# A change to a kernel

A Trainium2 kernel in raw Bass. Each change is traced through the code before it is run; then its result is given, and at the end why.

## The inputs

From the reference program:

~~~python
kernel_name = 'mk_prb_d4_jaxref_r8_2ae51d'
~~~

The reference program's inputs, by name, type and shape:

~~~text
L0_attn_x: float32 [16, 256, 128]
L0_attn_log_A: float32 [128, 64]
L0_attn_B_param: float32 [128, 64]
L0_attn_C_param: float32 [128, 64]
L0_attn_D_param: float32 [128]
L0_attn_log_dt: float32 [128]
L0_attn_ln_gamma: float32 [128]
L0_attn_ln_beta: float32 [128]
L0_attn_W_out: float32 [128, 128]
L0_attn_b_out: float32 [128]
L0_ffn_ln_scale: float32 [128]
L0_ffn_ln_bias: float32 [128]
L0_ffn_gate_w: float32 [8, 128]
L0_ffn_Wg: float32 [8, 128, 256]
L0_ffn_Wu: float32 [8, 128, 256]
L0_ffn_Wd: float32 [8, 256, 128]
L0_ffn_sWg: float32 [128, 256]
L0_ffn_sWu: float32 [128, 256]
L0_ffn_sWd: float32 [256, 128]
L1_attn_Wq: float32 [128, 128]
L1_attn_Wk: float32 [128, 128]
L1_attn_Wv: float32 [128, 128]
L1_attn_Wo: float32 [128, 128]
L1_attn_bo: float32 [128]
L1_ffn_w_gate: int32 [384, 128]
L1_ffn_w_up: int32 [384, 128]
L1_ffn_w_down: int32 [128, 384]
L2_attn_Wq: float32 [128, 128]
L2_attn_bq: float32 [128]
L2_attn_Wk: float32 [128, 128]
L2_attn_bk: float32 [128]
L2_attn_Wv: float32 [128, 128]
L2_attn_bv: float32 [128]
L2_attn_Wo: float32 [128, 128]
L2_attn_bo: float32 [128]
L2_ffn_w1_w: float32 [512, 128]
L2_ffn_w1_s: float32 [512]
L2_ffn_w2_w: float32 [512, 128]
L2_ffn_w2_s: float32 [512]
L2_ffn_h1_w: float32 [512, 512]
L2_ffn_h1_s: float32 [512]
L2_ffn_h2_w: float32 [512, 512]
L2_ffn_h2_s: float32 [512]
L2_ffn_w3_w: float32 [128, 512]
L2_ffn_w3_s: float32 [128]
L3_attn_Wq: float32 [128, 128]
L3_attn_Wk: float32 [128, 128]
L3_attn_Wv: float32 [128, 128]
L3_attn_Wo: float32 [128, 128]
L3_ffn_cn_w1: float32 [128, 128]
L3_ffn_cn_b1: float32 [128]
L3_ffn_cn_w2: float32 [128, 64]
L3_ffn_cn_b2: float32 [64]
L3_ffn_cn_w3: float32 [64, 32]
L3_ffn_cn_b3: float32 [32]
L3_ffn_cn_w4: float32 [32, 1]
L3_ffn_cn_b4: float32 [1]
L3_ffn_gc_w1: float32 [128, 64]
L3_ffn_gc_b1: float32 [64]
L3_ffn_gc_w2: float32 [64, 32]
L3_ffn_gc_b2: float32 [32]
L3_ffn_gc_w3: float32 [32, 1]
L3_ffn_gc_b3: float32 [1]
L3_ffn_adaptive_range: float32 [1]
~~~

## The kernel

This version passes the check below. Parts that the changes do not touch are left out, as marked.

~~~python
from contextlib import ExitStack
import concourse.bass as bass
from concourse import mybir
F32 = mybir.dt.float32
F16 = mybir.dt.float16
I32 = mybir.dt.int32
ALU = mybir.AluOpType
ACT = mybir.ActivationFunctionType
AX = mybir.AxisListType
P = 128
BATCH, SEQ, DM = 16, 256, 128
TILES = BATCH * SEQ // P
CHUNK = 512
NCH = BATCH * SEQ // CHUNK
TPC = CHUNK // P
NST = 64
NE = 8
INTER = 256
IT = INTER // P
# ... lines 20 to 25 stand in the diff
def spread(ap, dims):
    return bass.AP(tensor=ap.tensor, offset=ap.offset, ap=[list(ap.ap[0])] + dims)
class Program:
    def __init__(self, nc, ctx, dram, out):
        self.nc, self.ctx, self.dram, self.out = nc, ctx, dram, out
        self.stage_sems = ExitStack()
        self.used = []
    def sem(self, name):
        s = self.stage_sems.enter_context(self.nc.semaphore(name))
        self.used.append(s)
        return s
# ... lines 37 to 44 left out
        self.retired = []
    def sb(self, name, shape, dt=F32, ctx=None):
# ... lines 47 to 53 stand in the diff
    with nc.Block() as block:
        @block.gpsimd
        def _(pool):
            for count, name in enumerate(split):
                pool.tensor_copy(k.w_hi[name][:], k.w[name][:]).then_inc(hi_made, 1)
            for count, name in enumerate(split):
                pool.wait_ge(hi_made, count + 1)
                pool.tensor_tensor(k.w_lo[name][:], k.w[name][:], k.w_hi[name][:], ALU.subtract)
# ... lines 62 to 69 stand in the diff
            for t in range(TILES):
                if t >= 8:
                    dve.wait_ge(turned, t - 7)
                dve.tensor_scalar(z[:, t % 8, :], k.x[:, t, :], mv[:, t, 0:1], rstd[:, t:t + 1],
# ... lines 74 to 80 stand in the diff
                act.activation(k.xT[:, c * CHUNK:(c + 1) * CHUNK], k.ps[:, c % 2, :], ACT.Copy).then_inc(copied, 1)
        @block.tensor
        def _(pe):
            for t in range(TILES):
# ... lines 85 to 87 left out
                pe.transpose(k.ps[:, t // 4 % 2, t % 4 * P:t % 4 * P + P], z[:, t % 8, :], k.ident[:]).then_inc(turned, 1)
# ... lines 89 to 91 left out
QT = TILES // XQ
PAIRS, N_EX = (NE + 1) * IT, NE + 1
# ... lines 94 to 99 stand in the diff
    k.w_hi, k.w_lo = {}, {}
    k.late0 = [late for layer, late in k.late.items() if 0 < layer < UPTO]
    sb = lambda name, shape, dt=F32: k.sb(name, shape, dt, ctx=ctx)
    shared = sb("gate_up_then_toeplitz", [P, 2 * (NE + 1) * INTER])
    wg = {n: shared[:, m * (NE + 1) * INTER:(m + 1) * (NE + 1) * INTER].rearrange("p (e i) -> p e i", i=INTER)
          for m, n in enumerate("gu")}
    w_hi = {n: sb(f"w_hi_{n}", [P, NE + 1, INTER], F16) for n in "gu"}
    w_lo = {n: sb(f"w_lo_{n}", [P, NE + 1, INTER], F16) for n in "gu"}
    wd = sb("w_Wd", [P, NE + 1, IT, DM])
    w_out, gate = sb("w_W_out", [P, DM]), sb("w_gate", [P, NE])
    ffn_scale, ffn_bias, log_dt = (sb(f"w_{n}", [P, 1]) for n in ("ffn_scale", "ffn_bias", "log_dt"))
    gamma, beta, b_out = (sb(f"w_{n}", [P, DM]) for n in ("gamma", "beta", "b_out"))
    log_A, B, C = (sb(f"w_{n}", [P, NST]) for n in ("log_A", "B", "C"))
# ... lines 113 to 116 left out
    dt, ea, nr, cb = sb("ssm_dt", [P, 1]), sb("ssm_ea", [P, NST]), sb("ssm_nr", [P, NST]), sb("ssm_cb", [P, NST])
    rate_T = sb("ssm_rate_T", [P, 2, P // 2])
    powers = sb("ssm_powers", [P, 2, P // 2, KD])
    kn = sb("ssm_k", [P, 2, SEQ])
# ... lines 121 to 127 stand in the diff
    red, inv = sb("gate_red", [P, TILES]), sb("gate_inv", [P, TILES])
    weight = sb("gate_weight", [P, TILES, NE])
    toe = shared[:, 0:2 * CH * SEQ].rearrange("p (m c t) -> p m c t", m=2, c=CH)
    ysb = sb("conv_ysb", [P, 2, 2, SEQ])
    yc = sb("conv_chunk", [P, 2, CHUNK])
    sg, h = sb("ex_sg", [P, 2, CHUNK]), sb("ex_h_sb", [P, 3, IT, CHUNK])
# ... lines 134 to 140 stand in the diff
    v2_done, std2_done, s2_done = k.sem("second_v"), k.sem("second_s"), k.sem("second_r")
    ea_done, step = k.sem("ssm_pre"), k.sem("ssm_step")
    rate_mm, rate_copied, arg_ready, exp_done = k.sem("ssm_rate_mm"), k.sem("ssm_rate"), k.sem("ssm_arg"), k.sem("ssm_exp")
    factors_ready, k_mm, k_copied = k.sem("ssm_factors"), k.sem("ssm_mm"), k.sem("ssm_k_copied")
    k_stored, zero_set, rows_set = k.sem("ssm_stored"), k.sem("ssm_zeroed"), k.sem("stacked_rows_set")
    prepared, logits_done = k.sem("gate_prepared"), k.sem("gate_logits")
    chain, exped = k.sem("gate_chain"), k.sem("gate_exp")
    x_plus, w_hi_done, w_lo_done = k.sem("x_plus"), k.sem("w_hi"), k.sem("w_lo")
# ... lines 149 to 152 left out
    yc_in, o_mm, o_added = [k.sem(f"out_in{m}") for m in range(2)], k.sem("out_mm"), k.sem("out_added")
    gate_mm, up_mm, sg_ready, h_ready = k.sem("ex_gate"), k.sem("ex_up"), k.sem("ex_silu"), k.sem("ex_h")
# ... lines 155 to 160 stand in the diff
    KB = (KERNEL, LOGITS)
    rates = k.ps[:, KERNEL, SEQ:SEQ + P].rearrange("p (s c) -> p s c", s=2)
# ... lines 163 to 168 left out
    with nc.Block() as block:
        @block.sync
        def _(sp):
            xs = d["L0_attn_x"].rearrange("b (h p) d -> p (b h) d", p=P)
            def column(dst, src, sem):
                sp.dma_start(dst[:], src.rearrange("(p a) -> p a", a=1)).then_inc(sem, 16)
            def everywhere(dst, src, sem):
                sp.dma_start(dst[:], bass.AP(tensor=src.tensor, offset=src.offset, ap=[[0, P], [1, DM]])).then_inc(sem, 16)
# ... lines 177 to 196 stand in the diff
            for e in range(NE):
                sp.dma_start(wd[:, e], d["L0_ffn_Wd"][e].rearrange("(t p) d -> p t d", p=P)).then_inc(wd_in, 16)
            sp.dma_start(wd[:, NE], d["L0_ffn_sWd"].rearrange("(t p) d -> p t d", p=P)).then_inc(wd_in, 16)
            sp.dma_start(w_out[:], d["W_outT"]).then_inc(wout_in, 16)
            sp.wait_ge(zero_set, 1)
            sp.dma_start(k.kpad[:, SEQ:KPAD], zero[:]).then_inc(k_stored, 16)
            sp.wait_ge(k_copied, 2)
            for j in range(4):
# ... lines 205 to 210 stand in the diff
                src = bass.AP(tensor=k.kpad.tensor, offset=s * CH * KPAD, ap=[[1, P], [KPAD, CH], [1, SEQ]])
                sp.dma_start(toe[:, s % 2], src).then_inc(t_in[s % 2], 16)
            def store_y(s):
                sp.wait_ge(y_copied, s + 1)
                for j in range(4):
                    sp.dma_start(yv[s, j], ysb[32 * j:32 * j + BATCH, s % 2]).then_inc(y_stored[s % 2], 16)
            toeplitz(0)
            toeplitz(1)
            for s in range(STEPS):
# ... lines 220 to 241 stand in the diff
            sp.wait_ge(rows_set, 96)
        @block.gpsimd
        def _(pool):
            pool.memset(k.ident[:], 0.0).then_inc(const, 1)
# ... lines 246 to 249 left out
            pool.iota(order_i[:], pattern=[[-1, NE]], base=NE, channel_multiplier=0).then_inc(const, 1)
            pool.wait_ge(const, 5)
            for m in (k.ident, k.ident16):
                pool.affine_select(out=m[:], in_=m[:], compare_op=ALU.not_equal, fill=1.0, base=0,
                                   pattern=[[-1, P]], channel_multiplier=1).then_inc(ident_made, 1)
# ... lines 255 to 262 stand in the diff
            pool.wait_ge(const, 8)
            pool.affine_select(out=k.mask_qk[:], in_=k.mask_qk[:], compare_op=ALU.is_ge, fill=MASKED,
                               base=0, pattern=[[0, 4], [-1, P]], channel_multiplier=1)
            def split_x(c):
                at = slice(c * CHUNK, (c + 1) * CHUNK)
                pool.wait_ge(xT_ready, c + 1)
# ... lines 269 to 288 left out
            for c in range(1, NCH):
                residual(c)
                if c + 1 < NCH:
                    split_x(c + 1)
        @block.scalar
        def _(act):
# ... lines 295 to 300 stand in the diff
                act.activation(std[:, q * QT:q * QT + QT], mv[:, q * QT:q * QT + QT, 1], ACT.Sqrt,
                               bias=k.eps[:, 0:1]).then_inc(std_done, 1)
# ... lines 303 to 318 stand in the diff
            act.activation(pr[:], pr[:], ACT.Exp).then_inc(exped, 1)
            act.wait_ge(arg_ready, 2)
            act.activation(powers[:], powers[:], ACT.Exp).then_inc(exp_done, 1)
            for n in range(NCH * PAIRS):
                act.wait_ge(gate_mm, n + 1)
# ... lines 324 to 353 stand in the diff
                for c in range(64):
                    j, c4 = c % 4, c // 4
                    for half in range(2):
                        at = slice(64 * half, 64 * half + 64)
# ... lines 358 to 363 stand in the diff
                        row = (half * 4 + j) * KD
                        ins = pe.matmul(o, at_zero[:], d_row[:, row:row + KD], start=False, stop=True,
                                        skip_group_check=True)
                ins.then_inc(k_mm, 1)
            def product(bank, n, e, it, c):
                at = slice(c * CHUNK, (c + 1) * CHUNK)
                hi, lo = (part[n][:, e, it * P:it * P + P] for part in (w_hi, w_lo))
# ... lines 371 to 408 left out
            def project_out(c):
# ... lines 410 to 414 left out
                for t in range(TPC):
                    ins = pe.matmul(k.ps[:, CB[c % 2], t * P:t * P + P], yc[:, c % 2, t * P:t * P + P], w_out[:],
                                    start=True, stop=True)
                ins.then_inc(o_mm, 1)
# ... lines 419 to 428 stand in the diff
                    convolve(conv_step(ge))
                if out_chunk(ge) is not None:
                    if out_chunk(ge) == 0:
                        pe.wait_ge(wout_in, 16)
# ... lines 433 to 435 left out
        def _(dve):
            dve.memset(k.ps[:], 0.0)
            def statistics(q):
# ... lines 439 to 442 left out
                for t in range(q * QT, q * QT + QT):
                    dve.bn_aggr(mv[:, t, :], st[:, t, :]).then_inc(aggr_done, 1)
            def normalize(q):
                dve.wait_ge(std_done, q + 1)
                dve.reciprocal(rstd[:, q * QT:q * QT + QT], std[:, q * QT:q * QT + QT]).then_inc(rstd_done, 1)
                dve.wait_ge(rstd_done, q + 1)
# ... lines 449 to 475 stand in the diff
                n_chain += 1
                ins.then_inc(chain, 1)
                dve.wait_ge(chain, n_chain)
            def rows(a):
                return a[:].unsqueeze(2).to_broadcast([P, TILES, NE])
# ... lines 481 to 564 left out
            stats_at = {max((c + 1) * N_EX + 2, WOUT_AT + 2 + c): c for c in range(NCH - 1)}
            def next_statistics(c):
# ... lines 567 to 573 stand in the diff
                if ge == 0:
                    kernel_factors()
# ... lines 576 to 581 stand in the diff
                    second_norm(ge - 2)
                if ge >= 2 and (ge - 2) % N_EX == 0:
                    dve.wait_ge(x_plus, 2 * ((ge - 2) // N_EX) + 2)
# ... lines 585 to 593 left out
            add(NCH * N_EX - 2, NCH * N_EX)
# ... lines 595 to 606 stand in the diff
        self.kbl = [k.sb(f"{tag}_kbl{m}", [P, NG, 4, SEQ], F16, ctx=ctx) for m in range(2)]
        self.va = [k.sb(f"{tag}_va{m}", [P, 2, HEADS, 32], ctx=ctx) for m in range(2)]
    def load_scores(self, sp, b, m):
        src = self.qs[sl(b, 1)].rearrange("b (g c) r t -> (b c r) g t", g=NG)
        k_src = self.ks[sl(b, 1)].rearrange("b (g c) r t -> (b c r) g t", g=NG)
# ... lines 612 to 642 stand in the diff
            def project(c):
                xc = k.xT[:, c * CHUNK:(c + 1) * CHUNK]
                pe.wait_ge(xT_ready, c + 1)
                for n, (bank, w) in enumerate(((Q_B[c % 2], wq), (K_B[c % 2], wk))):
# ... lines 647 to 655 left out
            for c in range(NCH):
                if c >= 2:
                    pe.wait_ge(xT_ready, c - 1)
                for t in range(c * TPC, c * TPC + TPC):
                    pe.wait_ge(z_ready, t + 1)
                    pe.transpose(k.ps[:, T_B[c % 2], t % TPC * P:t % TPC * P + P], z_of(t), k.ident[:]).then_inc(turned, 1)
                if c:
                    project(c - 1)
# ... lines 664 to 670 stand in the diff
                    act.wait_ge(qk_mm, c * 2 + n + 1)
                    if c >= HB:
                        act.wait_ge(stored[c % HB], c // HB * 96)
                    act.activation(hi[:, c % HB, n, :], k.ps[:, bank, :], ACT.Copy).then_inc(hi_done, 1)
                act.wait_ge(v_mm, c + 1)
                act.activation(k.v[:, c * TPC:c * TPC + TPC, :], k.ps[:, V_B[c % 2], :].rearrange("p (t c) -> p t c", c=P),
                               ACT.Copy).then_inc(v_done, 1)
            for c in range(NCH):
                act.wait_ge(turned, c * TPC + TPC)
                act.activation(k.xT[:, c * CHUNK:(c + 1) * CHUNK], k.ps[:, T_B[c % 2], :], ACT.Copy).then_inc(xT_ready, 1)
                if c:
                    evacuate(c - 1)
# ... lines 683 to 690 stand in the diff
            def normalize(c):
                for t in range(c * TPC, c * TPC + TPC):
                    if z_out is None and t >= 8:
                        dve.wait_ge(turned, t - 7)
                    dve.tensor_scalar(z_of(t), k.x[:, t, :], mv[:, t, 0:1], rstd[:, t:t + 1],
                                      ALU.subtract, ALU.mult).then_inc(z_ready, 1)
            def low_parts(c):
                for n, bank in enumerate((Q_B[c % 2], K_B[c % 2])):
                    dve.wait_ge(hi_done, c * 2 + n + 1)
                    if c >= HB:
                        dve.wait_ge(stored[c % HB], c // HB * 96)
                    dve.tensor_tensor(lo[:, c % HB, n, :], k.ps[:, bank, :], hi[:, c % HB, n, :],
                                      ALU.subtract).then_inc(lo_done, 1)
            for c in range(NCH):
# ... lines 705 to 729 stand in the diff
    scale = 1.0 / float(HD) ** 0.5
    BLK = [(0, 0), (1, 0), (1, 1)]
    s_in, v_set, blk_set = at.s_in, at.v_set, at.blk_set
    qst, kst, qbl, kbl, va = at.qst, at.kst, at.qbl, at.kbl, at.va
# ... lines 734 to 741 left out
    back_copied, o_mm, x_added = k.sem(f"{tag}_bc"), k.sem(f"{tag}_o"), k.sem(f"{tag}_xa")
    S_B, T_B, PV_B, CT_B, MISC_B = (0, 1), (2, 3), (4, 5), 6, 7
    with ExitStack() as st, nc.Block() as block:
# ... lines 745 to 755 left out
        def steps(engine, step):
# ... lines 757 to 760 left out
            with engine.Fori(0, BATCH // 2 - 2) as j:
                step((j + 2, 0), (j + 1, 1), (j + 1, 0), (j, 1))
                step((j + 2, 1), (j + 2, 0), (j + 1, 1), (j + 1, 0))
            for s in range(BATCH, BATCH + 3):
# ... lines 765 to 770 stand in the diff
                at.load_scores(sp, b, m)
# ... lines 772 to 782 left out
            def step(new, mid, old, done):
# ... lines 784 to 794 left out
        def _(pool):
# ... lines 796 to 811 left out
            def step(new, mid, old, done):
# ... lines 813 to 847 left out
            def values(batch, g):
                h, m = batch
                pe.wait_ge(p_ready, 2 + b_of(batch) * 12 + g * 3 + 3)
                pe.wait_ge(p_masked, b_of(batch) * 8 + g * 2 + 2)
                pe.wait_ge(cx_ready, b_of(batch) * NG + g + 1)
                for j in range(4):
                    o = k.ps[32 * j:32 * j + 32, PV_B[g % 2], 0:SEQ]
                    pe.matmul(o, va[m][:, 0, 4 * g + j, :], p0[:, g, j, :], start=True, stop=False)
                    ins = pe.matmul(o[:, P:SEQ], va[m][:, 1, 4 * g + j, :], p1[:, g, j, :], start=False, stop=True)
                ins.then_inc(pv_mm, 1)
# ... lines 858 to 921 left out
        def _(act):
            act.sem_inc(p_ready, 2)
            act.sem_inc(back_copied, 1)
            def step(new, mid, old, done):
# ... lines 926 to 931 left out
                for g in range(NG):
# ... lines 933 to 937 left out
                    if old is not None:
                        b = b_of(old)
                        for n, (qt, kt) in enumerate(BLK):
# ... lines 941 to 943 left out
                            dst = p0[:, g, :, qt * P:qt * P + P] if kt == 0 else p1[:, g, :, :]
# ... lines 945 to 948 left out
        def _(dve):
# ... lines 950 to 978 left out
            def step(new, mid, old, done):
# ... lines 980 to 995 left out
                if done is not None:
# ... lines 997 to 1001 left out
                    dve.tensor_tensor(xs, xs, k.ps[:, CT_B, 0:SEQ].rearrange("p (t c) -> p t c", c=P),
                                      ALU.add).then_inc(x_added, 1)
# ... lines 1004 to 1006 left out
def ffn1(k):
# ... lines 1008 to 1014 stand in the diff
        wg, wu = k.sb("f1_wg", [P, HID1], ctx=st), k.sb("f1_wu", [P, HID1], ctx=st)
# ... lines 1016 to 1061 left out
        def _(dve):
# ... lines 1063 to 1071 left out
            def down(c):
                i = c[0] * 2 + c[1]
                dve.wait_ge(down_mm, i + 1)
                xs = k.x[:, sl(i * TPC, TPC), :]
                dve.tensor_tensor(xs, xs, k.ps[:, 6 + c[1], :].rearrange("p (t c) -> p t c", c=P),
# ... lines 1077 to 1083 stand in the diff
WIN = 3
def layer2_body(k):
    nc, w = k.nc, k.w
    prep = k.sem("l2_prep")
    q_mm, copied, pj_ready, s_mm = k.sem("w_qkv"), k.sem("w_copied"), k.sem("w_pj"), k.sem("w_s")
    m_cp, mx_step, d_ready, e_ready = k.sem("w_m"), k.sem("w_mx"), k.sem("w_d"), k.sem("w_e")
    tail_step, y_ready = k.sem("w_tail"), k.sem("w_y")
    a_mm, sg_ready, h_ready = k.sem("f2_a"), k.sem("f2_sg"), k.sem("f2_h")
    b_mm, g1_done, c_mm, g2_done = k.sem("f2_b"), k.sem("f2_g1"), k.sem("f2_c"), k.sem("f2_g2")
    d_mm, x_added = k.sem("f2_d"), k.sem("f2_x")
    OUT_B, W_B = 4, (5, 6, 7)
    scale = 1.0 / float(HD) ** 0.5
    MXS, TLS = 2, 10
    with ExitStack() as st, nc.Block() as block:
        h1 = k.sb("f2_h1", [P, KT2, CHUNK], ctx=st)
        h2 = k.sb("f2_h2", [P, KT2, CHUNK], ctx=st)
# ... lines 1100 to 1130 left out
        def _(pe):
# ... lines 1132 to 1136 left out
            with pe.Fori(0, NCH // 2) as pair:
                for i in (pair * 2, pair * 2 + 1):
                    at = sl(i * CHUNK, CHUNK)
                    def product(bank, name, t):
                        hi, lo = (part[name][:, t * P:t * P + P] for part in (k.w_hi, k.w_lo))
# ... lines 1142 to 1218 left out
        def _(dve):
# ... lines 1220 to 1225 left out
            with dve.Fori(0, NCH // 2) as pair:
                for i in (pair * 2, pair * 2 + 1):
# ... lines 1228 to 1265 left out
                    dve.wait_ge(d_mm, 1 + i + 1)
                    xs = k.x[:, sl(i * TPC, TPC), :]
                    dve.tensor_tensor(xs, xs, k.ps[:, OUT_B, :].rearrange("p (t c) -> p t c", c=P),
                                      ALU.add).then_inc(x_added, 1)
                    dve.wait_ge(x_added, 1 + i + 1)
                    for t in range(TPC):
                        dve.bn_stats(k.st[:, sl(i * TPC + t, 1), :], k.x[:, sl(i * TPC + t, 1), :])
def layer2_weights(k, c, weight, everywhere, column):
    d = k.dram
    for n in "qkvo":
        weight(c, "a2" + n, [P, DM], d[f"a2{n}T"])
    for n in "qkv":
        column(c, "a2b" + n, d["L2_attn_b" + n])
# ... lines 1279 to 1292 left out
        for part, name in ((k.w_hi, "hi"), (k.w_lo, "lo")):
# ... lines 1294 to 1340 left out
def coupling(k, beta, z):
    nc, w = k.nc, k.w
    G = range(GROUPS)
# ... lines 1344 to 1347 left out
    factor, turned = [k.sem(f"c_factor{g}") for g in G], [k.sem(f"c_twisted{g}") for g in G]
    out_ready, x_plus = [k.sem(f"c_out{g}") for g in G], [k.sem(f"c_xplus{g}") for g in G]
    x_final, stored = k.sem("c_x_final"), k.sem("out_stored")
    HT = GT // 2
    LAST = CYCLES - 1
    with ExitStack() as st, nc.Block() as block:
# ... lines 1354 to 1478 left out
        def _(sp):
            dst = k.out.rearrange("b (h p) d -> p (b h) d", p=P)
# ... lines 1481 to 1497 left out
def layer3(k):
    w, beta = k.w, k.beta
    loads_arrived(k, 3)
    with ExitStack() as c:
        z = k.sb("xn_tok3", [P, TILES, DM], ctx=c)
# ... lines 1503 to 1509 stand in the diff
UPTO = 99
def loads_arrived(k, layer):
    arrived, loads = k.late[layer]
# ... lines 1513 to 1524 left out
def layer1(k):
    loads_arrived(k, 1)
    w = k.w
# ... lines 1528 to 1534 stand in the diff
    with ExitStack() as ctx:
        k = Program(nc, ctx, dram, out)
        k.ps = ctx.enter_context(nc.psum_tensor("banks", [P, 8, 512], F32))
        k.x = k.sb("x_res", [P, TILES, DM])
        k.xT = k.sb("xnT", [P, BATCH * SEQ])
# ... lines 1540 to 1545 stand in the diff
        k.yT = nc.dram_tensor("conv_out", (DM, BATCH, SEQ), F32).ap()
        k.stacked = {tag: tuple(nc.dram_tensor(f"{tag}_{n}_stacked", (BATCH, P, ROWS, SEQ), F16).ap() for n in "qk")
# ... lines 1548 to 1552 left out
        def column(c, name, src):
            weight(c, name, [P, 1], src.rearrange("(p a) -> p a", a=1))
# ... lines 1555 to 1557 left out
        for layer, declare in ((1, lambda: layer1_weights(k, ctx, weight, everywhere)),
# ... lines 1559 to 1561 left out
            k.late[layer] = (ctx.enter_context(nc.semaphore(f"weights{layer}_arrived")), k.loads)
# ... lines 1563 to 1617 left out
~~~

## The check

Each version is built for the chip and then run in the instruction-level simulator with its race detector on. The run must end, and the outputs must be finite and agree with the reference within bounds. A version can fail by a data race, a semaphore race, a deadlock, NaN or inf, wrong values, a read of memory that it has not written, or a refusal by the build. The simulator fills memory that was never written with NaN and refuses most reads of bytes that still belong to an earlier tile.

## Change 1, to the kernel above

~~~diff
--- before.py
+++ after.py
@@ -20,6 +20,7 @@
 HEADS, HD = 16, 8
 NG = 4
 EPS = 1e-5
+ZEROS = 1024
 MASKED = -60000.0
 def sl(i, n):
     return bass.ds(i, n)
@@ -47,7 +48,7 @@
         return (ctx or self.ctx).enter_context(self.nc.sbuf_tensor(name, shape, dt))
 def norm(k, tag, split):
     nc = k.nc
-    aggr_done, std_done = k.sem(f"{tag}_aggr"), k.sem(f"{tag}_std")
+    std_done = k.sem(f"{tag}_std")
     rstd_done, z_ready, turned = k.sem(f"{tag}_rstd"), k.sem(f"{tag}_z"), k.sem(f"{tag}_turned")
     copied, hi_made = k.sem(f"{tag}_copied"), k.sem(f"{tag}_weights_hi")
     mv, std, rstd, z = k.mv, k.std, k.rstd, k.z8
@@ -62,8 +63,6 @@
             k.clear_retired(pool)
         @block.vector
         def _(dve):
-            for t in range(TILES):
-                dve.bn_aggr(mv[:, t, :], k.st[:, t, :]).then_inc(aggr_done, 1)
             dve.wait_ge(std_done, 1)
             dve.reciprocal(rstd[:], std[:]).then_inc(rstd_done, 1)
             dve.wait_ge(rstd_done, 1)
@@ -74,7 +73,6 @@
                                   ALU.subtract, ALU.mult).then_inc(z_ready, 1)
         @block.scalar
         def _(act):
-            act.wait_ge(aggr_done, TILES)
             act.activation(std[:], mv[:, :, 1], ACT.Sqrt, bias=k.eps[:, 0:1]).then_inc(std_done, 1)
             for c in range(NCH):
                 act.wait_ge(turned, 4 * c + 4)
@@ -94,6 +92,7 @@
 CH = 8
 STEPS = DM // CH
 CONV_AT, WOUT_AT = 8, 30
+E_FIRST = 3
 KD = 16
 def layer0(k, ctx):
     nc, d = k.nc, k.dram
@@ -121,7 +120,7 @@
     d_row, at_zero = sb("ssm_d_row", [1, P]), sb("ssm_at_zero", [1, KD])
     u = [k.w[n][:].rearrange("p k o -> p (k o)").rearrange("p (b d) -> p b d", d=DM) for n in ("h1", "h2")]
     zero = sb("ssm_zero", [P, P])
-    row_const = sb("stacked_rows", [P, 2, SEQ], F16)
+    ones16 = sb("ones16", [HEADS, SEQ], F16)
     v2, std2, s2 = sb("second_var", [P, TILES]), sb("second_std", [P, TILES]), sb("second_rstd", [P, TILES])
     gs, bias = sb("gate_scaled", [P, NE]), sb("gate_bias", [P, P])
     pr, first, second, tmp = (sb(f"gate_{n}", [P, TILES, NE]) for n in ("p", "first", "second", "tmp"))
@@ -134,7 +133,8 @@
     st, mv, std, rstd = k.st, k.mv, k.std, k.rstd
     x_in = [k.sem(f"x_arrived{q}") for q in range(XQ)]
     ssm_in, gate_in, ln_in = k.sem("ssm_weights_in"), k.sem("gate_weights_in"), k.sem("ln_weights_in")
-    gu_in, wd_in, wout_in = k.sem("gate_up_in"), k.sem("down_in"), k.sem("w_out_in")
+    gu_in = [k.sem(f"gate_up_in{m}") for m in range(2)]
+    wd_in, wout_in, rate_in, row_in = k.sem("down_in"), k.sem("w_out_in"), k.sem("ssm_rate_in"), k.sem("ssm_row_in")
     const, ident_made = k.sem("constants"), k.sem("ident_made")
     stats_done, aggr_done, std_done = k.sem("n0_stats"), k.sem("n0_aggr"), k.sem("n0_std")
     rstd_done, z_ready, turned, xT_ready = k.sem("n0_rstd"), k.sem("n0_z"), k.sem("n0_turned"), k.sem("n0_xT")
@@ -155,6 +155,7 @@
     down_mm, acc_done = k.sem("ex_down"), k.sem("ex_acc")
     GB, UB, OB, CB = (0, 1), (2, 3), (4, 5), (6, 7)
     LOGITS, KERNEL = 6, 7
+    PARTS = (slice(0, E_FIRST), slice(E_FIRST, N_EX))
     lg = k.ps[:, LOGITS, 0:TILES * NE].rearrange("p (t e) -> p t e", e=NE)
     lb = k.ps[:, LOGITS, TILES * NE:TILES * NE + NE]
     yv = k.yT.rearrange("(s g j) b t -> s j b g t", g=2, j=4)
@@ -177,20 +178,24 @@
             def load_x(q):
                 sp.dma_start(k.x[:, q * QT:q * QT + QT, :], xs[:, q * QT:q * QT + QT, :]).then_inc(x_in[q], 16)
             load_x(0)
+            column(log_dt, d["L0_attn_log_dt"], rate_in)
+            sp.dma_start(log_A[:], d["L0_attn_log_A"]).then_inc(rate_in, 16)
             load_x(1)
-            column(log_dt, d["L0_attn_log_dt"], ssm_in)
-            sp.dma_start(log_A[:], d["L0_attn_log_A"]).then_inc(ssm_in, 16)
+            sp.dma_start(gate[:], d["gate_wT"]).then_inc(gate_in, 16)
+            column(ffn_scale, d["L0_ffn_ln_scale"], gate_in)
+            column(ffn_bias, d["L0_ffn_ln_bias"], gate_in)
             load_x(2)
             sp.dma_start(B[:], d["L0_attn_B_param"]).then_inc(ssm_in, 16)
             sp.dma_start(C[:], d["L0_attn_C_param"]).then_inc(ssm_in, 16)
             load_x(3)
-            sp.dma_start(d_row[:], d["D_row"].rearrange("(a p) -> a p", a=1)).then_inc(ssm_in, 16)
-            sp.dma_start(gate[:], d["gate_wT"]).then_inc(gate_in, 16)
-            column(ffn_scale, d["L0_ffn_ln_scale"], gate_in)
-            column(ffn_bias, d["L0_ffn_ln_bias"], gate_in)
             for n in "gu":
-                sp.dma_start(wg[n][:, 0:NE, :], d["L0_ffn_W" + n].rearrange("e p i -> p e i")).then_inc(gu_in, 16)
-                sp.dma_start(wg[n][:, NE, :], d["L0_ffn_sW" + n]).then_inc(gu_in, 16)
+                sp.dma_start(wg[n][:, 0:E_FIRST, :],
+                             d["L0_ffn_W" + n][0:E_FIRST].rearrange("e p i -> p e i")).then_inc(gu_in[0], 16)
+            for n in "gu":
+                sp.dma_start(wg[n][:, E_FIRST:NE, :],
+                             d["L0_ffn_W" + n][E_FIRST:NE].rearrange("e p i -> p e i")).then_inc(gu_in[1], 16)
+                sp.dma_start(wg[n][:, NE, :], d["L0_ffn_sW" + n]).then_inc(gu_in[1], 16)
+            sp.dma_start(d_row[:], d["D_row"].rearrange("(a p) -> a p", a=1)).then_inc(row_in, 16)
             everywhere(gamma, d["L0_attn_ln_gamma"], ln_in)
             everywhere(beta, d["L0_attn_ln_beta"], ln_in)
             everywhere(b_out, d["L0_attn_b_out"], ln_in)
@@ -205,6 +210,7 @@
                 dst = bass.AP(tensor=k.kpad.tensor, offset=j * KPAD, ap=[[KD, KD], [4 * KPAD, 2 * KD], [1, KD]])
                 sp.dma_start(dst, kn[32 * j:32 * j + KD].rearrange("p h (c b) -> p (h c) b", b=KD)).then_inc(k_stored, 16)
             sp.wait_ge(k_stored, 80)
+            sp.wait_ge(w_lo_done, 4)
             def toeplitz(s):
                 if s >= 2:
                     sp.wait_ge(c_mm, s - 1)
@@ -220,22 +226,22 @@
                 if s + 2 < STEPS:
                     toeplitz(s + 2)
                 store_y(s)
-            for arrived, weights in k.late0:
-                for dst, from_dram in weights:
-                    sp.dma_start(dst, from_dram).then_inc(arrived, 16)
             for m in range(2):
                 sp.wait_ge(y_stored[m], STEPS // 2 * 64)
-            sp.wait_ge(zero_set, 2)
-            zeros = row_const[:, 0, :].unsqueeze(1).to_broadcast([P, BATCH, SEQ])
-            ones = row_const[0:HEADS, 1, :].unsqueeze(1).to_broadcast([HEADS, BATCH, SEQ])
-            for stacks in k.stacked.values():
-                for dst in stacks:
-                    sp.dma_start(dst[:, :, 3, :].rearrange("b c t -> c b t"), zeros).then_inc(rows_set, 16)
             for c in range(NCH):
                 if c >= 2:
                     sp.wait_ge(o_mm, c - 1)
                 sp.dma_start(yc[:, c % 2].rearrange("d (b t) -> d b t", b=2),
                              k.yT[:, 2 * c:2 * c + 2, :]).then_inc(yc_in[c % 2], 16)
+            for arrived, weights in k.late0:
+                for dst, from_dram in weights:
+                    sp.dma_start(dst, from_dram).then_inc(arrived, 16)
+            sp.wait_ge(zero_set, 2)
+            zeros = k.zero16[:, 0:SEQ].unsqueeze(1).to_broadcast([P, BATCH, SEQ])
+            ones = ones16[:].unsqueeze(1).to_broadcast([HEADS, BATCH, SEQ])
+            for stacks in k.stacked.values():
+                for dst in stacks:
+                    sp.dma_start(dst[:, :, 3, :].rearrange("b c t -> c b t"), zeros).then_inc(rows_set, 16)
             sp.wait_ge(rows_set, 64)
             for _, ks in k.stacked.values():
                 sp.dma_start(ks[:, 0:P:HD, 3, :].rearrange("b c t -> c b t"), ones).then_inc(rows_set, 16)
@@ -255,8 +261,8 @@
             pool.tensor_copy(lags[:], lags_i[:]).then_inc(const, 1)
             pool.tensor_copy(order[:], order_i[:]).then_inc(const, 1)
             pool.memset(zero[:], 0.0).then_inc(zero_set, 1)
-            pool.memset(row_const[:, 0, :], 0.0)
-            pool.memset(row_const[:, 1, :], 1.0)
+            pool.memset(k.zero16[:], 0.0)
+            pool.memset(ones16[:], 1.0)
             pool.memset(at_zero[:, 0:KD - 1], 0.0)
             pool.memset(at_zero[:, KD - 1:KD], 1.0).then_inc(zero_set, 1)
             pool.memset(k.mask_qk[:], 0.0).then_inc(const, 1)
@@ -295,6 +301,13 @@
             def copy_turned(c):
                 act.wait_ge(turned, 4 * c + 4)
                 act.activation(k.xT[:, c * CHUNK:(c + 1) * CHUNK], k.ps[:, OB[c % 2], :], ACT.Copy).then_inc(xT_ready, 1)
+            def high_parts(m):
+                act.wait_ge(gu_in[m], 32 + 32 * m)
+                for n in "gu":
+                    act.activation(w_hi[n][:, PARTS[m]], wg[n][:, PARTS[m]], ACT.Copy).then_inc(w_hi_done, 1)
+            act.wait_ge(rate_in, 32)
+            act.activation(dt[:], log_dt[:], ACT.Exp).then_inc(ea_done, 1)
+            act.activation(ea[:], log_A[:], ACT.Exp).then_inc(ea_done, 1)
             act.wait_ge(const, 5)
             for q in range(XQ):
                 act.wait_ge(aggr_done, q * QT + QT)
@@ -303,16 +316,11 @@
                 if q >= 1:
                     copy_turned(2 * q - 2)
                     copy_turned(2 * q - 1)
+            high_parts(0)
             act.wait_ge(v2_done, 2)
             act.activation(std2[:], v2[:], ACT.Sqrt, bias=k.eps[:, 0:1]).then_inc(std2_done, 1)
             copy_turned(6)
             copy_turned(7)
-            act.wait_ge(gu_in, 64)
-            for n in "gu":
-                act.activation(w_hi[n][:], wg[n], ACT.Copy).then_inc(w_hi_done, 1)
-            act.wait_ge(ssm_in, 80)
-            act.activation(dt[:], log_dt[:], ACT.Exp).then_inc(ea_done, 1)
-            act.activation(ea[:], log_A[:], ACT.Exp).then_inc(ea_done, 1)
             act.wait_ge(rate_mm, 1)
             act.activation(rate_T[:], rates, ACT.Copy).then_inc(rate_copied, 1)
             act.wait_ge(chain, 4)
@@ -324,30 +332,43 @@
                 if n >= 2:
                     act.wait_ge(h_ready, n - 1)
                 act.activation(sg[:, n % 2, :], k.ps[:, GB[n % 2], :], ACT.Silu).then_inc(sg_ready, 1)
-                if n == 3:
+                if n == 0:
+                    high_parts(1)
+                if n == 5:
                     act.wait_ge(k_mm, 1)
                     for half in range(2):
                         act.activation(kn[:, half, :], k.ps[:, KB[half], 0:SEQ], ACT.Copy).then_inc(k_copied, 1)
         @block.tensor
         def _(pe):
+            def rate_turns():
+                pe.wait_ge(step, 2)
+                for half in range(2):
+                    at = slice(64 * half, 64 * half + 64)
+                    for n, a in enumerate((nr, cb)):
+                        ins = pe.matmul(rates[at, n, :], a[at, :], k.ident[at, at], start=True, stop=True)
+                ins.then_inc(rate_mm, 1)
+            def logits(c):
+                pe.wait_ge(xT_ready, c + 1)
+                for t in range(c * TPC, c * TPC + TPC):
+                    pe.matmul(lg[:, t, :], k.xT[:, t * P:t * P + P], gs[:], start=True, stop=True)
             pe.wait_ge(ident_made, 2)
-            for t in range(TILES):
-                if t % 4 == 0 and t >= 8:
-                    pe.wait_ge(xT_ready, t // 4 - 1)
-                pe.wait_ge(z_ready, t + 1)
-                pe.transpose(k.ps[:, OB[t // 4 % 2], t % 4 * P:t % 4 * P + P], z[:, t, :], k.ident[:]).then_inc(turned, 1)
-            pe.wait_ge(step, 2)
-            for half in range(2):
-                at = slice(64 * half, 64 * half + 64)
-                for n, a in enumerate((nr, cb)):
-                    ins = pe.matmul(rates[at, n, :], a[at, :], k.ident[at, at], start=True, stop=True)
-            ins.then_inc(rate_mm, 1)
-            pe.wait_ge(prepared, 2)
-            for t in range(TILES):
-                if t % 4 == 0:
-                    pe.wait_ge(xT_ready, t // 4 + 1)
-                pe.matmul(lg[:, t, :], k.xT[:, t * P:t * P + P], gs[:], start=True, stop=True)
-            pe.matmul(lb, bias[:], gate[:], start=True, stop=True).then_inc(logits_done, 1)
+            for c in range(NCH):
+                if c >= 2:
+                    pe.wait_ge(xT_ready, c - 1)
+                for t in range(c * TPC, c * TPC + TPC):
+                    pe.wait_ge(z_ready, t + 1)
+                    pe.transpose(k.ps[:, OB[c % 2], t % 4 * P:t % 4 * P + P], z[:, t, :], k.ident[:]).then_inc(turned, 1)
+                if c == 2:
+                    rate_turns()
+                    pe.wait_ge(prepared, 2)
+                    pe.matmul(lb, bias[:], gate[:], start=True, stop=True)
+                if c >= 2:
+                    logits(c - 2)
+            logits(NCH - 2)
+            pe.wait_ge(xT_ready, NCH)
+            for t in range(TILES - TPC, TILES):
+                ins = pe.matmul(lg[:, t, :], k.xT[:, t * P:t * P + P], gs[:], start=True, stop=True)
+            ins.then_inc(logits_done, 1)
             def kernel_sums():
                 pe.wait_ge(factors_ready, 1)
                 pe.wait_ge(chain, 2)
@@ -358,6 +379,7 @@
                         pe.matmul(k.ps[32 * j:32 * j + KD, KB[half], c4 * KD:c4 * KD + KD], powers[at, 0, c, :],
                                   powers[at, 1, c, :], start=(c4 == 0), stop=False, skip_group_check=True)
                 pe.wait_ge(zero_set, 2)
+                pe.wait_ge(row_in, 16)
                 for half in range(2):
                     for j in range(4):
                         o = k.ps[32 * j:32 * j + KD, KB[half], 0:SEQ].rearrange("p (c b) -> p c b", b=KD)[:, :, KD - 1]
@@ -419,10 +441,13 @@
             pe.wait_ge(w_lo_done, 2)
             for ge in range(NCH * N_EX):
                 c, e = ge // N_EX, ge % N_EX
+                if ge == E_FIRST:
+                    pe.wait_ge(w_lo_done, 4)
                 gate_up(c, e)
                 if ge == 1:
+                    pe.wait_ge(wd_in, 16 * N_EX)
+                if ge == 2:
                     kernel_sums()
-                    pe.wait_ge(wd_in, 16 * N_EX)
                 if ge:
                     down((ge - 1) // N_EX, (ge - 1) % N_EX)
                 if conv_step(ge) is not None:
@@ -449,27 +474,31 @@
                 for t in range(q * QT, q * QT + QT):
                     dve.tensor_scalar(z[:, t, :], k.x[:, t, :], mv[:, t, 0:1], rstd[:, t:t + 1],
                                       ALU.subtract, ALU.mult).then_inc(z_ready, 1)
+            def low_parts(m):
+                for i, n in enumerate("gu"):
+                    dve.wait_ge(w_hi_done, 2 * m + i + 1)
+                    dve.tensor_tensor(w_lo[n][:, PARTS[m]], wg[n][:, PARTS[m]], w_hi[n][:, PARTS[m]],
+                                      ALU.subtract).then_inc(w_lo_done, 1)
             statistics(0)
             for q in range(XQ):
                 if q + 1 < XQ:
                     statistics(q + 1)
+                if q == 1:
+                    dve.wait_ge(ea_done, 2)
+                    dve.tensor_scalar(nr[:], ea[:], dt[:, 0:1], -1.0, ALU.mult, ALU.mult).then_inc(step, 1)
+                    dve.wait_ge(ssm_in, 32)
+                    dve.scalar_tensor_tensor(out=cb[:], in0=B[:], scalar=dt[:, 0:1], in1=C[:],
+                                             op0=ALU.mult, op1=ALU.mult).then_inc(step, 1)
+                    dve.wait_ge(gate_in, 48)
+                    dve.tensor_scalar(gs[:], gate[:], ffn_scale[:, 0:1], None, ALU.mult).then_inc(prepared, 1)
+                    dve.tensor_copy(bias[:], ffn_bias[:].to_broadcast([P, P])).then_inc(prepared, 1)
                 normalize(q)
             dve.tensor_tensor(v2[:], rstd[:], rstd[:], ALU.mult).then_inc(v2_done, 1)
-            dve.wait_ge(gate_in, 48)
-            dve.tensor_scalar(gs[:], gate[:], ffn_scale[:, 0:1], None, ALU.mult).then_inc(prepared, 1)
-            dve.tensor_copy(bias[:], ffn_bias[:].to_broadcast([P, P])).then_inc(prepared, 1)
             dve.wait_ge(v2_done, 1)
             dve.tensor_tensor(v2[:], v2[:], mv[:, :, 1], ALU.mult).then_inc(v2_done, 1)
+            low_parts(0)
             dve.wait_ge(std2_done, 1)
             dve.reciprocal(s2[:], std2[:]).then_inc(s2_done, 1)
-            for m, n in enumerate("gu"):
-                dve.wait_ge(w_hi_done, m + 1)
-                dve.tensor_tensor(w_lo[n][:], wg[n], w_hi[n][:], ALU.subtract).then_inc(w_lo_done, 1)
-            dve.wait_ge(ea_done, 2)
-            dve.tensor_scalar(nr[:], ea[:], dt[:, 0:1], -1.0, ALU.mult, ALU.mult).then_inc(step, 1)
-            dve.wait_ge(ssm_in, 80)
-            dve.scalar_tensor_tensor(out=cb[:], in0=B[:], scalar=dt[:, 0:1], in1=C[:],
-                                     op0=ALU.mult, op1=ALU.mult).then_inc(step, 1)
             n_chain = 0
             def link(ins):
                 nonlocal n_chain
@@ -567,7 +596,10 @@
                 dve.wait_ge(acc_done, (c + 1) * N_EX)
                 dve.wait_ge(o_added, c + 1)
                 for t in range(c * TPC, c * TPC + TPC):
-                    dve.bn_stats(st[:, t, :], k.x[:, t, :])
+                    dve.bn_stats(st[:, t, :], k.x[:, t, :]).then_inc(stats_done, 1)
+                dve.wait_ge(stats_done, TILES + c * TPC + TPC)
+                for t in range(c * TPC, c * TPC + TPC):
+                    dve.bn_aggr(mv[:, t, :], st[:, t, :])
             dve.wait_ge(ln_in, 48)
             for ge in range(NCH * N_EX):
                 gated(ge)
@@ -576,6 +608,7 @@
                     gate_probabilities()
                     pick(first, pr)
                 if ge == 1:
+                    low_parts(1)
                     gate_second()
                     gate_weights()
                 if 1 < ge <= XQ + 1:
@@ -595,12 +628,16 @@
             add(NCH * N_EX - 1, NCH * N_EX)
             next_statistics(NCH - 1)
 ROWS = 4
+HB = 3
 class Heads:
     def __init__(self, k, tag, ctx):
         self.tag = tag
         self.qs, self.ks = k.stacked[tag]
         self.s_in = [k.sem(f"{tag}_sin{m}") for m in range(2)]
         self.v_set, self.blk_set = k.sem(f"{tag}_vs"), k.sem(f"{tag}_bs")
+        self.stored = [k.sem(f"{tag}_st{m}") for m in range(HB)]
+        self.hi = k.sb(f"{tag}_hi_sb", [P, HB, 2, CHUNK], F16, ctx=ctx)
+        self.lo = k.sb(f"{tag}_lo_sb", [P, HB, 2, CHUNK], F16, ctx=ctx)
         self.qst = [k.sb(f"{tag}_qst{m}", [P, NG, SEQ], F16, ctx=ctx) for m in range(2)]
         self.kst = [k.sb(f"{tag}_kst{m}", [P, NG, SEQ], F16, ctx=ctx) for m in range(2)]
         self.qbl = [k.sb(f"{tag}_qbl{m}", [P, NG, 4, SEQ], F16, ctx=ctx) for m in range(2)]
@@ -612,31 +649,20 @@
         sp.dma_start(self.qst[m][:], src).then_inc(self.s_in[m], 16)
         for q in range(4):
             sp.dma_start(self.kbl[m][32 * q:32 * q + 32, :, q, :], k_src[32 * q:32 * q + 32]).then_inc(self.s_in[m], 16)
-def front(k, at, z_out, wq, wk, wv):
+def front(k, at, z_out, wq, wk, wv, aggregated):
     nc, tag = k.nc, at.tag
     aggr_done, std_done, rstd_done = k.sem(f"{tag}_aggr"), k.sem(f"{tag}_std"), k.sem(f"{tag}_rstd")
     z_ready, turned, xT_ready = k.sem(f"{tag}_z"), k.sem(f"{tag}_turned"), k.sem(f"{tag}_xT")
     qk_mm, v_mm = k.sem(f"{tag}_qk"), k.sem(f"{tag}_v")
     hi_done, lo_done, v_done = k.sem(f"{tag}_hi"), k.sem(f"{tag}_lo"), k.sem(f"{tag}_vd")
-    HB = 3
-    stored = [k.sem(f"{tag}_st{m}") for m in range(HB)]
     T_B, Q_B, K_B, V_B = (0, 1), (2, 3), (4, 5), (6, 7)
-    st, mv, std, rstd = k.st, k.mv, k.std, k.rstd
-    with ExitStack() as ctx, nc.Block() as block:
-        hi = k.sb(f"{tag}_hi_sb", [P, HB, 2, CHUNK], F16, ctx=ctx)
-        lo = k.sb(f"{tag}_lo_sb", [P, HB, 2, CHUNK], F16, ctx=ctx)
+    mv, std, rstd = k.mv, k.std, k.rstd
+    hi, lo, stored = at.hi, at.lo, at.stored
+    with nc.Block() as block:
         def z_of(t):
             return k.z8[:, t % 8, :] if z_out is None else z_out[:, t, :]
         @block.gpsimd
         def _(pool):
-            for m in range(2):
-                pool.memset(at.kbl[m][:], 0.0).then_inc(at.blk_set, 1)
-            for m in range(2):
-                pool.memset(at.qbl[m][:], 0.0).then_inc(at.blk_set, 1)
-                pool.memset(at.va[m][:], 0.0).then_inc(at.v_set, 1)
-            pool.wait_ge(at.v_set, 2)
-            for m in range(2):
-                pool.memset(at.va[m][:, :, :, HD:HD + 1], 1.0).then_inc(at.v_set, 1)
             k.clear_retired(pool)
         @block.tensor
         def _(pe):
@@ -664,7 +690,8 @@
             project(NCH - 1)
         @block.scalar
         def _(act):
-            act.wait_ge(aggr_done, TILES)
+            if not aggregated:
+                act.wait_ge(aggr_done, TILES)
             act.activation(std[:], mv[:, :, 1], ACT.Sqrt, bias=k.eps[:, 0:1]).then_inc(std_done, 1)
             def evacuate(c):
                 for n, bank in enumerate((Q_B[c % 2], K_B[c % 2])):
@@ -683,8 +710,9 @@
             evacuate(NCH - 1)
         @block.vector
         def _(dve):
-            for t in range(TILES):
-                dve.bn_aggr(mv[:, t, :], st[:, t, :]).then_inc(aggr_done, 1)
+            if not aggregated:
+                for n in range(TILES):
+                    dve.bn_aggr(mv[:, n, :], k.st[:, n, :]).then_inc(aggr_done, 1)
             dve.wait_ge(std_done, 1)
             dve.reciprocal(rstd[:], std[:]).then_inc(rstd_done, 1)
             dve.wait_ge(rstd_done, 1)
@@ -705,25 +733,43 @@
                 normalize(c)
                 if c >= 2:
                     low_parts(c - 2)
+                if c == 4:
+                    for m in range(2):
+                        dve.memset(at.va[m][:], 0.0).then_inc(at.v_set, 1)
+                if c == 6:
+                    dve.wait_ge(at.v_set, 2)
+                    for m in range(2):
+                        dve.memset(at.va[m][:, :, :, HD:HD + 1], 1.0).then_inc(at.v_set, 1)
             low_parts(NCH - 2)
             low_parts(NCH - 1)
         @block.sync
         def _(sp):
+            for block_tiles in (at.kbl, at.qbl):
+                for tile in block_tiles:
+                    flat = tile[:].rearrange("p g j t -> p (g j t)").rearrange("p (n z) -> p n z", z=ZEROS)
+                    sp.dma_start(flat, k.zero16[:].unsqueeze(1).to_broadcast([P, NG * 4 * SEQ // ZEROS, ZEROS])
+                                 ).then_inc(at.blk_set, 16)
+            def rows(dst, c, first, step, n):
+                return dst[2 * c:2 * c + 2, :, first:first + step * (n - 1) + 1:step, :].rearrange("b c r t -> c b r t")
+            def twice(part, c, n):
+                return part[:, c % HB, n, :].rearrange("p (b t) -> p b t", b=2).unsqueeze(2).to_broadcast([P, 2, 2, SEQ])
+            def once(part, c, n):
+                return part[:, c % HB, n, :].rearrange("p (b t) -> p b t", b=2)
             def store(c):
                 sp.wait_ge(lo_done, c * 2 + 2)
-                for dst, n, parts in ((at.qs, 0, (hi, hi, lo)), (at.ks, 1, (hi, lo, hi))):
-                    for r, part in enumerate(parts):
-                        sp.dma_start(dst[2 * c:2 * c + 2, :, r, :].rearrange("b c t -> c b t"),
-                                     part[:, c % HB, n, :].rearrange("p (b t) -> p b t", b=2)).then_inc(stored[c % HB], 16)
+                for b in range(2):
+                    sp.dma_start(rows(at.qs, c, 0, 1, 2)[:, b], twice(hi, c, 0)[:, b]).then_inc(stored[c % HB], 16)
+                    sp.dma_start(rows(at.ks, c, 0, 2, 2)[:, b], twice(hi, c, 1)[:, b]).then_inc(stored[c % HB], 16)
+                for dst, n, r in ((at.qs, 0, 2), (at.ks, 1, 1)):
+                    sp.dma_start(dst[2 * c:2 * c + 2, :, r, :].rearrange("b c t -> c b t"),
+                                 once(lo, c, n)).then_inc(stored[c % HB], 16)
             for c in range(NCH):
                 store(c)
                 if c == 2:
                     sp.wait_ge(stored[0], 96)
+                    sp.wait_ge(at.blk_set, 64)
                     for m in range(2):
-                        sp.wait_ge(at.blk_set, m + 1)
                         at.load_scores(sp, m, m)
-            for m in range(HB):
-                sp.wait_ge(stored[m], (NCH - m + HB - 1) // HB * 96)
     k.free_retired()
 def attend(k, at, wo, bo):
     nc, tag = k.nc, at.tag
@@ -765,6 +811,8 @@
                 step(None, of(s - 1), of(s - 2), of(s - 3))
         @block.sync
         def _(sp):
+            for m in range(HB):
+                sp.wait_ge(at.stored[m], (NCH - m + HB - 1) // HB * 96)
             def load_scores(batch):
                 b, m = b_of(batch), batch[1]
                 sp.wait_ge(s_mm, b * 12 + 1)
@@ -1008,7 +1056,7 @@
     nc, w = k.nc, k.w
     dequant = k.sem("f1_dequant")
     gate_mm, up_mm, sg_ready, h_ready = k.sem("f1_gate"), k.sem("f1_up"), k.sem("f1_silu"), k.sem("f1_h")
-    down_mm, added = k.sem("f1_down"), k.sem("f1_add")
+    down_mm, added, stats_done = k.sem("f1_down"), k.sem("f1_add"), k.sem("f1_stats")
     with ExitStack() as st, nc.Block() as block:
         sg = k.sb("f1_sg", [P, KT1, CHUNK], ctx=st)
         h = k.sb("f1_h_sb", [P, 2, KT1, CHUNK], ctx=st)
@@ -1077,7 +1125,11 @@
                                   ALU.add).then_inc(added, 1)
                 dve.wait_ge(added, i + 3)
                 for t in range(TPC):
-                    dve.bn_stats(k.st[:, sl(i * TPC + t, 1), :], k.x[:, sl(i * TPC + t, 1), :])
+                    dve.bn_stats(k.st[:, sl(i * TPC + t, 1), :], k.x[:, sl(i * TPC + t, 1), :]).then_inc(stats_done, 1)
+                if isinstance(i, int) and i >= NCH - 2:
+                    dve.wait_ge(stats_done, i * TPC + TPC)
+                    for t in range(0 if c[1] == 0 else i * TPC, i * TPC + TPC):
+                        dve.bn_aggr(k.mv[:, t, :], k.st[:, t, :])
             passes(dve, gated, down)
 HID2 = 512
 KT2 = HID2 // P
@@ -1503,7 +1555,7 @@
         with ExitStack() as a:
             k.v = k.sb("v_all3", [P, TILES, DM], ctx=a)
             at = Heads(k, "at3", a)
-            front(k, at, z, w["a3q"], w["a3k"], w["a3v"])
+            front(k, at, z, w["a3q"], w["a3k"], w["a3v"], False)
             attend(k, at, w["a3o"], None)
         global_net(k, beta)
         coupling(k, beta, z)
@@ -1528,7 +1580,7 @@
     with ExitStack() as a:
         k.v = k.sb("v_all1", [P, TILES, DM], ctx=a)
         at = Heads(k, "at1", a)
-        front(k, at, None, w["a1q"], w["a1k"], w["a1v"])
+        front(k, at, None, w["a1q"], w["a1k"], w["a1v"], True)
         attend(k, at, w["a1o"], w["a1bo"])
     ffn1(k)
 def build(nc, dram, out):
@@ -1540,6 +1592,7 @@
         k.ident, k.ident16 = k.sb("ident", [P, P]), k.sb("ident16", [P, P], F16)
         k.mask_qk = k.sb("mask_qk", [P, 4, P], F16)
         k.eps = k.sb("eps", [P, 1])
+        k.zero16 = k.sb("zero16", [P, ZEROS], F16)
         k.st, k.mv = k.sb("ln_stats", [P, TILES, 6]), k.sb("ln_mv", [P, TILES, 2])
         k.std, k.rstd, k.z8 = k.sb("ln_std", [P, TILES]), k.sb("ln_rstd", [P, TILES]), k.sb("ln_z", [P, 8, DM])
         k.kpad = nc.dram_tensor("kernel_padded", (DM, KPAD), F32).ap()
~~~

### Trace

**1. The hunks.**
- Constants: `ZEROS = 1024`, `E_FIRST = 3`, and `HB = 3` moved to module level.
- `norm`: `aggr_done`, the 32 `bn_aggr` and the scalar wait are removed. `k.mv` must now arrive full.
- Layer 0 tiles and semaphores: `row_const` becomes `ones16` [16,256] plus the global `k.zero16` [128,1024] F16. `gu_in` becomes two semaphores; `rate_in` and `row_in` are new.
- Layer 0 sync: loads are reordered, `w_lo_done >= 4` precedes the toeplitz loads, and `yc` loads come before late weights.
- Layer 0 scalar: dt/ea Exp first, `high_parts(0)` before std2, `high_parts(1)` at n=0, kernel copy at n=5.
- Layer 0 tensor: rate matmuls, bias and logits are interleaved with the transposes (banks 4, 5, 6, 7). `kernel_sums` moves to ge=2.
- Layer 0 vector: nr, cb, gs and bias at q=1; `low_parts(0/1)`; `bn_aggr` in `next_statistics`.
- `Heads`/`front`/`attend`: `hi`, `lo`, `stored` live in `Heads`. Zeroing of `kbl`/`qbl` is by DMA, `va` by vector. Stores are regrouped and the final waits move to `attend`.
- `ffn1`: `stats_done`, with `bn_aggr` for i = 6 and 7.

**2. Load counts.** `rate_in`: log_dt and log_A give 32; the wait is 32. `ssm_in`: B and C give 32; the wait is 32. `gate_in`: three loads give 48; the wait is 48. `gu_in[0]`: two loads give 32 = `32 + 32*0`. `gu_in[1]`: four loads give 64 = `32 + 32*1`. `row_in`: one load, 16. All are full totals, as the Trainium skill's DMA page requires (only the full count means the data landed). The sync queue issues them before its first wait, `zero_set`.

**3. Start-up order across engines.** Scalar computes dt and ea (`ea_done` 2), then std(0). At q=0 vector runs `statistics(1)` (`aggr_done` 16) and `normalize(0)`. At q=1 it runs `statistics(2)`, waits `ea_done` 2, then `ssm_in` and `gate_in`, then `std_done` 2. Scalar q=1 issues std(1) before `copy_turned(0)`, so no cycle forms. Tensor c=2 waits `xT_ready` 1, transposes tiles 8..11 and waits `step` 2 and `prepared` 2, both issued before `normalize(1)`. Scalar q=2 copies chunks 2 and 3; tensor c=4 needs `xT_ready` 3, and c=5 needs 4. Scalar q=3 copies 4 and 5; tensor c=7 needs `xT_ready` 6. That closes.

**4. After the quarters.** Can `high_parts(0)` and `low_parts(0)` block each other through v2? Vector finishes v2 (`v2_done` 2) before `low_parts(0)`, which waits `w_hi_done` 1 and 2. Scalar makes those before its wait on `v2_done`. Vector then waits `std2_done`, which follows. No cycle.

**5. Logits and banks.** `rates` lies in bank 7, columns 256..383. `lg` is bank 6, columns 0..255, and `lb` is bank 6, columns 256..263. Transposes use banks 4 and 5. Every logits matmul is a group of its own with `start=True`, so clearing bits in bank 6 loses no sum. `lb` is now before the last logits; does `logits_done` cover it? The Trainium skill's TensorE page states that matmuls complete in program order, so the increment on the last one covers it. `logits(c-2)` needs `xT_ready` c-1, exactly the wait at the head of the trip; `logits(6)` waits 7, and the tail waits 8. Scalar reads bank 7 after `rate_mm`, and tensor touches bank 7 again only from `kernel_sums` on.

**6. Split of the expert weights.** Tensor starts with `w_lo_done` 2, so experts 0..2 are ready; ge=3 waits 4. Scalar n=0 does Silu then `high_parts(1)`. Vector ge=0 needs the Silus of n=0 and 1, neither of which needs vector work of `low_parts(1)`. Vector ge=1 then takes `w_hi_done` 3 and 4. Writes to rows 3..8 are disjoint from tensor's reads of rows 0..2. `toe` overlays `shared`, 4096 of 4608 floats. Could toeplitz(0) overwrite unread weights? `sp.wait_ge(w_lo_done, 4)` closes that, since the vector subtracts follow both scalar reads.

**7. `kernel_sums` at ge=2.** Scalar n=5 needs `gate_mm` 6, made by `gate_up(0, 2)`, before tensor enters `kernel_sums`. Then `k_mm` frees scalar. `factors_ready` comes from vector ge=0. The first convolution is at ge=8 (`CONV_AT`). `wd_in` 144 is still waited at ge=1, before the first `down`.

**8. Sync tail of layer 0.** The `yc` loads wait `o_mm`, which of the `yc` loads needs only earlier ones. Late weights may overwrite `u` in `h1`/`h2`; they are later than before, after all `y_copied`. `rows_set`: four DMAs to 64, two more to 96. `k.zero16` and `ones16` have no increment; is `zero_set` 2 enough? The last memset of `at_zero`, which follows both, carries it. The GPSIMD page says each core takes instructions in order and completion joins all eight cores, idle ones included, so both earlier memsets are done.

**9. Early aggregation, layer 0.** Trips are ge 32, 33, 34, 38, 47, 56, 65, then the tail: eight distinct chunks. The wait is `TILES + c*TPC + TPC`: 36 first, 64 last. It assumes 32 increments from `statistics`, whose body is partly left out. The later `aggr_done` wait counts one per tile, which agrees. Printed reads of `mv` are all long done by ge=32.

**10. Early aggregation, `ffn1`.** For i=6 the wait is 28 and tiles 0..27 are aggregated. For i=7 the wait is 32 and tiles 28..31 follow. This needs `passes` to give both as Python integers; `passes` is left out, so it stays open. No printed line contradicts it. The callers of `norm` are also left out.

**11. `front` stores.** Per chunk: 2·2 + 2 = 6 DMAs, 96, matching every constant. `rows(at.qs, c, 0, 1, 2)` slices 0:2, rows 0 and 1 = hi. `rows(at.ks, c, 0, 2, 2)` slices 0:3:2, rows 0 and 2 = hi. lo goes to q row 2 and k row 1. These are the old contents. `twice(...)[:, b]` is [128,2,256], like its destination. At c=2 `stored[0] >= 96` is chunk 0 alone, batches 0 and 1, which is what is loaded.

**12. Moved final waits.** `attend`'s sync queue waits 3·96, 3·96 and 2·96 before any further load. Chunks 0,3,6 / 1,4,7 / 2,5 agree. Are `hi`/`lo` freed while DMAs read them? They are entered on the `Heads` context, which covers `attend`. `stored` is made beside `s_in`, which already crossed that block edge with DMAs in flight.

**13. Zeroing.** 4·4·256/1024 = 4 repeats of `zero16`; a repeated source is allowed. Four DMAs give 64, waited in full before `load_scores` writes `kbl`. `va`: `v_set` reaches 2, is waited at c=6, then goes to 4. Any wait of `attend` on `blk_set` would stand in left-out lines; a plain wait of up to 4 is met by 64.

**14. Space.** `hi` and `lo` are 6144 B each, 12288 B now held through `attend`; layer 0 grows by about 1.5 KiB. Totals cannot be formed because allocations are left out.

**15. Weighing.** No printed line yields a fault. The riskiest new access is toeplitz over the half-split weights, closed by `sp.wait_ge(w_lo_done, 4)`. The DMAs that cross into `attend` are closed by its first waits. Open remainders are `passes`, `blk_set` in `attend`, and space. The forecast is a pass.

Verdict before the run: it passes the check (chance of passing: 80 in 100).

### Result

The version passed the check. It also gave the right result on a Trainium2 chip.

## Why change 1 passed

A near version failed with a data race:

~~~text
RaceCondition: Single-core race (core 0)
WRITE(gate_up_then_toeplitz) without proper synchronization with prior op READ(gate_up_then_toeplitz) which is DVE instruction #130, but this WRITE is only synchronized with DVE instructions through #129. The current op is SDMA packets on HWDGE queue of SP (qSPDynamicHW) engines 0,1,2,3,4,5,6,7,8,9,10,11,12,13,14,15 (#36 on engine 0).
Prior Instruction I-3501 : DVE TensorTensor wait:S[w_hi]>=3 out=[dt.float16@w_lo_g_set+768:[[2304, 128], [1, 1536]]] in=[dt.float32@gate_up_then_toeplitz_set+768:[[4608, 128], [1, 1536]], dt.float16@w_hi_g_set+768:[[2304, 128], [1, 1536]]] op=AluOpType.subtract  update:S[w_lo]++1
[cut]
~~~

From that version to this one (the hunks that bear on the fault; 8 others are left out):

~~~diff
--- before.py
+++ after.py
@@ -211,4 +211,5 @@
                 sp.dma_start(dst, kn[32 * j:32 * j + KD].rearrange("p h (c b) -> p (h c) b", b=KD)).then_inc(k_stored, 16)
             sp.wait_ge(k_stored, 80)
+            sp.wait_ge(w_lo_done, 4)
             def toeplitz(s):
                 if s >= 2:
~~~

The riskiest place is `toe`, a view of the first 4096 of the 4608 floats of `shared`, whose raw gate and up weights are still being split. Change 1 moves experts 3 to 8 to `low_parts(1)`, issued by vector at ge=1. The sync queue reaches `toeplitz(0)` through `k_copied` and `k_stored`. That chain starts in `kernel_sums`, issued at ge=2, before tensor's own `pe.wait_ge(w_lo_done, 4)` at ge=3. So nothing in it orders the late subtracts. `sp.wait_ge(w_lo_done, 4)` does, and the scalar reads too, because each subtract waits for `w_hi_done`.

The near version lacks that line. Its message names a DVE subtract with `S[w_hi]>=3`, reading `gate_up_then_toeplitz` from float 768 (3·256) for 1536 floats (6·256): experts 3 to 8 of the gate weights. The write is by SP's queue, likely `toeplitz(0)`, and is synchronized only through #129 while the read is #130.

In the kernel before the change, tensor's `pe.wait_ge(w_lo_done, 2)` covered both whole-tensor subtracts before any expert work, so `k_mm` and `k_copied` came after them. The deciding rule comes from the code and the message: a DMA that reuses a buffer needs a wait reaching its last compute reader. The passing version also ran right on the chip; no chip run of the near version is shown.

The trace in hindsight. The forecast was right. Step 6 decided it: it asked whether `toeplitz(0)` could overwrite unread weights and closed it with `sp.wait_ge(w_lo_done, 4)`, exactly the line the near version lacks. Steps 9 and 10 rested on left-out bodies (`statistics`, `passes`), step 13 on what left-out lines of `attend` might do with `blk_set`, step 14 on an unformed space total, and step 6 on the unprinted body of `gated` for what vector needs at ge=0. The pass settles that the build accepts the space and that the counts and order in these places hold in the simulated run.

To carry over. When a weight conversion is split so that part of it runs after the consumers start, recheck every later DMA that reuses the source buffer: the wait chain that used to cover the whole conversion may now cover only the first part.
